# A change to a kernel

A Trainium2 kernel in Tile for eight cores. Each change is traced through the code before it is run; then its result is given, and at the end why.

## The inputs

From the reference program:

~~~python
kernel_name = 'mk_seq_postln_d1_jaxref_r4_5ff5ba'
~~~

The reference program's inputs, by name, type and shape, before any split over the cores:

~~~text
L0_attn_x: bfloat16 [4, 1024, 512]
L0_attn_wq: bfloat16 [512, 512]
L0_attn_bq: bfloat16 [512]
L0_attn_wk: bfloat16 [512, 512]
L0_attn_bk: bfloat16 [512]
L0_attn_wv: bfloat16 [512, 512]
L0_attn_bv: bfloat16 [512]
L0_attn_wo: bfloat16 [512, 512]
L0_attn_bo: bfloat16 [512]
L0_ffn_gate_w: bfloat16 [8, 512]
L0_ffn_w_gate: bfloat16 [8, 256, 512]
L0_ffn_w_up: bfloat16 [8, 256, 512]
L0_ffn_w_down: bfloat16 [8, 512, 256]
L0_ffn_sh_gate: bfloat16 [512, 512]
L0_ffn_sh_up: bfloat16 [512, 512]
L0_ffn_sh_down: bfloat16 [512, 512]
L0_ffn_se_gate_w: bfloat16 [1, 512]
~~~

## The kernel

This version passes the check below. Lines that stand in the diff are not repeated here, as marked.

~~~python
# ... lines 1 to 3 stand in the diff
from concourse.kernels.custom_comms.mesh import tile_mesh_allgather_device
BF = mybir.dt.bfloat16
F32 = mybir.dt.float32
ACT = mybir.ActivationFunctionType
# ... lines 8 to 14 stand in the diff
    nc = tc.nc
    out = outs[0]
    x = ins["L0_attn_x"][0]
    pid = nc.partition_id()
    half = pid % 2
    with (
        tc.sbuf_pool(name="w", bufs=1) as wp,
        tc.sbuf_pool(name="a", bufs=1) as ap_,
        tc.sbuf_pool(name="wk", bufs=2) as wk,
        tc.psum_pool(name="ps", bufs=2) as psS,
# ... lines 25 to 303 stand in the diff
~~~

## The check

Each version is built for the chip and then run in the instruction-level simulator with its race detector on. The run must end, and the outputs must be finite and agree with the reference within bounds. A version can fail by a data race, a semaphore race, a deadlock, NaN or inf, wrong values, a read of memory that it has not written, or a refusal by the build. The simulator fills memory that was never written with NaN and refuses most reads of bytes that still belong to an earlier tile. Tile gives a tile its slot at its first write; tiles of one tag take their slots in the order in which the code first writes them, while other ready work may be reordered; a deadlock over slots is found when the kernel is built. The race detector takes semaphore waits and drains, with what follows from them, as order. Queue order serves between TensorE's matmuls and transposes, except in the row-tile case below; on another engine it does not order a compute instruction's write after an earlier compute instruction's read, whatever the distance. It also counts as data races, when nothing orders them, two engines on one PSUM bank and 32-partition quadrant, reads included; two matmuls from different row tiles of one tiling mode into one bank and quadrant; and two Pool instructions in which different Q7 cores both read or both write the same 16 partitions, the cores being counted from each operand's start partition. A wait on an engine's compute instruction covers its earlier compute instructions. Most reads of SBUF or PSUM bytes last written under another tensor's name are refused, padding included.

## Change 1, to the kernel above

~~~diff
--- before.py
+++ after.py
@@ -1,3 +1,4 @@
+import struct
 import concourse.bass as bass
 import concourse.tile as tile
 from concourse import mybir
@@ -8,7 +9,9 @@
 OP = mybir.AluOpType
 AX = mybir.AxisListType
 S_C = 3.2
-EXP_BIAS = -10.0
+SHIFT0 = 10.0
+SAFE_LO, SAFE_HI = 1e29, 1e30
+MINUS1X2 = struct.unpack("<f", b"\x80\xbf\x80\xbf")[0]
 def input_shard_spec():
     return {"L0_attn_x": (("core_a", "core_b"), None, None)}
 def kernel(tc, ins, outs):
@@ -25,279 +28,436 @@
         tc.psum_pool(name="pm", bufs=2) as psM,
         tc.psum_pool(name="pv", bufs=1) as psV,
     ):
-        def mm():
-            return psM.tile([128, 512], F32, name="mm", tag="mm")
-        identf = wp.tile([128, 128], F32, name="identf")
-        ident = wp.tile([128, 128], BF, name="ident")
-        nc.gpsimd.memset(identf[:], 0.0)
-        nc.gpsimd.affine_select(out=identf[:], in_=identf[:], compare_op=OP.not_equal,
-                                fill=1.0, base=0, pattern=[[-1, 128]], channel_multiplier=1)
-        nc.vector.tensor_copy(ident[:], identf[:])
-        E = wp.tile([128, 128], BF, name="E")
-        nc.vector.memset(E[:], 0.0)
-        for src, dst in ((0, 32), (64, 96), (32, 0), (96, 64)):
-            nc.vector.memset(E[src:src + 32, dst:dst + 1], 1.0)
-        ones1 = wp.tile([1, 128], BF, name="ones1")
-        nc.vector.memset(ones1[:], 1.0)
-        mhalf = wp.tile([128, 1], F32, name="mhalf")
-        nc.vector.memset(mhalf[:], -0.5)
-        xT = ap_.tile([128, 4, 1024], BF, name="xT")
-        nc.sync.dma_start_transpose(out=xT[:], in_=x[:, :])
-        def loadT(name, src2d, k, rows):
-            t = wp.tile([128, k, rows], BF, name=name)
-            nc.sync.dma_start_transpose(out=t[:], in_=src2d)
-            return t
-        wqT = loadT("wqT", ins["L0_attn_wq"][:, :], 4, 512)
-        wkT = loadT("wkT", ins["L0_attn_wk"][:, :], 4, 512)
-        wvT = loadT("wvT", ins["L0_attn_wv"][:, :], 4, 512)
-        woT = loadT("woT", ins["L0_attn_wo"][:, :], 4, 512)
-        shgT = loadT("shgT", ins["L0_ffn_sh_gate"][:, :], 4, 512)
-        shuT = loadT("shuT", ins["L0_ffn_sh_up"][:, :], 4, 512)
-        shdT = loadT("shdT", ins["L0_ffn_sh_down"][:, :], 4, 512)
-        wgT = loadT("wgT", ins["L0_ffn_w_gate"][:, :, :].flatten_outer_dims(), 4, 2048)
-        wuT = loadT("wuT", ins["L0_ffn_w_up"][:, :, :].flatten_outer_dims(), 4, 2048)
-        wdT = loadT("wdT", ins["L0_ffn_w_down"][:, :, :].flatten_outer_dims(), 2, 4096)
-        bqT = wp.tile([128, 4], BF, name="bqT")
-        bvT = wp.tile([128, 4], BF, name="bvT")
-        with nc.allow_non_contiguous_dma(reason="512-element bias vectors"):
-            nc.gpsimd.dma_start(out=bqT[:], in_=ins["L0_attn_bq"][:].rearrange("(j p) -> p j", p=128))
-            nc.gpsimd.dma_start(out=bvT[:], in_=ins["L0_attn_bv"][:].rearrange("(j p) -> p j", p=128))
-        bo = wp.tile([1, 512], BF, name="bo")
-        nc.gpsimd.dma_start(out=bo[:], in_=ins["L0_attn_bo"][:].rearrange("(o c) -> o c", o=1))
-        g9 = wp.tile([9, 512], BF, name="g9")
-        nc.gpsimd.dma_start(out=g9[0:8, :], in_=ins["L0_ffn_gate_w"][:, :])
-        nc.gpsimd.dma_start(out=g9[8:9, :], in_=ins["L0_ffn_se_gate_w"][:, :])
-        xres = ap_.tile([128, 4, 512], BF, name="xres")
-        nc.sync.dma_start(out=xres[:], in_=x[bass.ds(half * 512, 512), :].rearrange("(j p) c -> p j c", p=128))
-        bqs = wp.tile([128, 4], F32, name="bqs")
-        nc.vector.tensor_copy(bqs[:], bqT[:])
-        xqT = ap_.tile([128, 4, 512], BF, name="xqT")
-        nc.vector.tensor_copy(xqT[:], xT[:, :, bass.ds(half * 512, 512)])
-        RS = 1.0 / 32.0 ** 0.5
-        QA = ap_.tile([128, 4, 512], BF, name="QA")
-        QB = ap_.tile([128, 4, 512], BF, name="QB")
-        KA = ap_.tile([128, 4, 1024], BF, name="KA")
-        KB = ap_.tile([128, 4, 1024], BF, name="KB")
-        V = ap_.tile([128, 8, 16, 33], BF, name="V")
-        nc.gpsimd.memset(V[:], 1.0)
-        ksum = ap_.tile([128, 4, 2], F32, name="ksum")
-        kmean = ap_.tile([128, 4], F32, name="kmean")
-        kss = ap_.tile([128, 4], F32, name="kss")
-        for j in range(4):
-            kt_ = wk.tile([128, 1024], BF, name="kraw")
-            for hh in range(2):
+        with tc.block(name="main", schedule_with_timeline_sim=True):
+            def mm():
+                return psM.tile([128, 512], F32, name="mm", tag="mm")
+            def loadT(name, src2d, k, rows):
+                t = wp.tile([128, k, rows], BF, name=name)
+                nc.sync.dma_start_transpose(out=t[:], in_=src2d)
+                return t
+            xT = ap_.tile([128, 4, 1024], BF, name="xT")
+            x_own = x[bass.ds(half * 512, 512), :]
+            x_oth = x[bass.ds((1 - half) * 512, 512), :]
+            wqT = loadT("wqT", ins["L0_attn_wq"][:, :], 4, 512)
+            nc.sync.dma_start_transpose(out=xT[:, :, 0:512], in_=x_own)
+            wkT = loadT("wkT", ins["L0_attn_wk"][:, :], 4, 512)
+            nc.sync.dma_start_transpose(out=xT[:, :, 512:1024], in_=x_oth)
+            wvT = loadT("wvT", ins["L0_attn_wv"][:, :], 4, 512)
+            woT = loadT("woT", ins["L0_attn_wo"][:, :], 4, 512)
+            shgT = loadT("shgT", ins["L0_ffn_sh_gate"][:, :], 4, 512)
+            shuT = loadT("shuT", ins["L0_ffn_sh_up"][:, :], 4, 512)
+            shdT = loadT("shdT", ins["L0_ffn_sh_down"][:, :], 4, 512)
+            wgT = loadT("wgT", ins["L0_ffn_w_gate"][:, :, :].flatten_outer_dims(), 4, 2048)
+            wuT = loadT("wuT", ins["L0_ffn_w_up"][:, :, :].flatten_outer_dims(), 4, 2048)
+            wdT = loadT("wdT", ins["L0_ffn_w_down"][:, :, :].flatten_outer_dims(), 2, 4096)
+            bqT = wp.tile([128, 4], BF, name="bqT")
+            bvT = wp.tile([128, 4], BF, name="bvT")
+            with nc.allow_non_contiguous_dma(reason="512-element bias vectors"):
+                nc.gpsimd.dma_start(out=bqT[:], in_=ins["L0_attn_bq"][:].rearrange("(j p) -> p j", p=128))
+                nc.gpsimd.dma_start(out=bvT[:], in_=ins["L0_attn_bv"][:].rearrange("(j p) -> p j", p=128))
+            bo = wp.tile([1, 512], BF, name="bo")
+            nc.gpsimd.dma_start(out=bo[:], in_=ins["L0_attn_bo"][:].rearrange("(o c) -> o c", o=1))
+            g9 = wp.tile([9, 512], BF, name="g9")
+            nc.gpsimd.dma_start(out=g9[0:8, :], in_=ins["L0_ffn_gate_w"][:, :])
+            nc.gpsimd.dma_start(out=g9[8:9, :], in_=ins["L0_ffn_se_gate_w"][:, :])
+            xres = ap_.tile([128, 4, 512], BF, name="xres")
+            nc.sync.dma_start(out=xres[:], in_=x_own.rearrange("(j p) c -> p j c", p=128))
+            QA = ap_.tile([128, 4, 512], BF, name="QA")
+            QB = ap_.tile([128, 4, 512], BF, name="QB")
+            KA = ap_.tile([128, 4, 1024], BF, name="KA")
+            KB = ap_.tile([128, 4, 1024], BF, name="KB")
+            V = ap_.tile([128, 8, 16, 33], BF, name="V")
+            warm = wp.tile([128, 1], F32, name="warm")
+            nc.vector.memset(warm[:], 0.0)
+            nc.scalar.activation(out=warm[:], in_=warm[:], func=ACT.Exp)
+            mhalf = wp.tile([128, 1], F32, name="mhalf")
+            nc.vector.memset(mhalf[:], -0.5)
+            E = wp.tile([128, 128], BF, name="E")
+            nc.vector.memset(E[:], 0.0)
+            for src, dst in ((0, 32), (64, 96), (32, 0), (96, 64)):
+                nc.vector.memset(E[src:src + 32, dst:dst + 1], S_C * S_C / 256.0)
+            nc.vector.memset(V[:, :, :, 32:33], 1.0)
+            for j0, j1 in ((0, 1), (1, 4)):
+                for t, eng in ((KA, nc.vector), (KB, nc.gpsimd)):
+                    for r in (32, 96):
+                        eng.memset(t[r:r + 1, j0:j1, :].bitcast(F32), MINUS1X2)
+            onesq = wp.tile([128, 128], BF, name="onesq")
+            nc.vector.memset(onesq[:], 1.0)
+            ones1 = wp.tile([1, 128], BF, name="ones1")
+            nc.vector.memset(ones1[:], 1.0)
+            identf = wp.tile([128, 128], F32, name="identf")
+            ident = wp.tile([128, 128], BF, name="ident")
+            nc.gpsimd.memset(identf[:], 0.0)
+            nc.gpsimd.affine_select(out=identf[:], in_=identf[:], compare_op=OP.not_equal,
+                                    fill=1.0, base=0, pattern=[[-1, 128]], channel_multiplier=1)
+            nc.vector.tensor_copy(ident[:], identf[:])
+            RS = 1.0 / 32.0 ** 0.5
+            bqs = wp.tile([128, 4], F32, name="bqs")
+            nc.vector.tensor_scalar(out=bqs[:], in0=bqT[:], scalar1=RS, scalar2=None, op0=OP.mult)
+            ksum = ap_.tile([128, 4, 2], F32, name="ksum")
+            kneg = ap_.tile([128, 4], F32, name="kneg")
+            kss = ap_.tile([128, 4], F32, name="kss")
+            Ejs, qsqs = {}, {}
+            wz = wp.tile([128, 512], BF, name="wz")
+            nc.vector.memset(wz[:], 0.0)
+            pw = mm()
+            for _ in range(14):
+                nc.tensor.matmul(pw[:], lhsT=wz[:, 0:128], rhs=wz[:], start=True, stop=True)
+            def k_proj(j):
+                kr = wk.tile([128, 1024], BF, name="kraw")
+                for hh in range(2):
+                    p = mm()
+                    for c in range(4):
+                        nc.tensor.matmul(p[:], lhsT=wkT[:, c, j * 128:(j + 1) * 128],
+                                         rhs=xT[:, c, hh * 512:(hh + 1) * 512],
+                                         start=(c == 0), stop=(c == 3))
+                    nc.scalar.activation(out=kr[:, hh * 512:(hh + 1) * 512], in_=p[:], func=ACT.Identity,
+                                         accum_out=ksum[:, j, hh:hh + 1])
+                nc.vector.tensor_scalar(out=kneg[:, j:j + 1], in0=ksum[:, j, 0:1], scalar1=ksum[:, j, 1:2],
+                                        scalar2=-1.0 / 1024, op0=OP.add, op1=OP.mult)
+                sqj = wk.tile([128, 256], BF, name="sqj")
+                nc.scalar.activation(out=sqj[:], in_=kr[:, 0:256], func=ACT.Square,
+                                     bias=kneg[:, j:j + 1], accum_out=kss[:, j:j + 1])
+                Ej = wk.tile([128, 128], BF, name="Ej")
+                nc.vector.tensor_scalar(out=Ej[:], in0=E[:], scalar1=kss[:, j:j + 1], scalar2=None, op0=OP.mult)
+                for eng, dst, do, so in ((nc.vector, KA, 0, 0), (nc.vector, KA, 64, 64),
+                                         (nc.vector, KB, 0, 32), (nc.vector, KB, 64, 96)):
+                    eng.tensor_scalar(out=dst[do:do + 32, j, :], in0=kr[so:so + 32, :],
+                                      scalar1=kneg[so:so + 32, j:j + 1], scalar2=None, op0=OP.add)
+                Ejs[j] = Ej
+            def k_shift(j):
+                p2 = mm()
+                nc.tensor.matmul(p2[:], lhsT=Ejs.pop(j)[:], rhs=qsqs.pop(j)[:], start=True, stop=True)
+                sh = wk.tile([128, 512], F32, name="sh")
+                nc.vector.tensor_scalar(out=sh[:].bitcast(mybir.dt.int32), in0=p2[:].bitcast(mybir.dt.int32),
+                                        scalar1=0.5, scalar2=float(0x1FBD1DF5), op0=OP.mult, op1=OP.add)
+                for dst, do, so in ((QA, 32, 32), (QA, 96, 96), (QB, 32, 0), (QB, 96, 64)):
+                    nc.vector.tensor_scalar(out=dst[do:do + 1, j, :], in0=sh[so:so + 1, :], scalar1=SHIFT0,
+                                            scalar2=None, op0=OP.add)
+            def q_proj(j):
                 p = mm()
                 for c in range(4):
-                    nc.tensor.matmul(p[:], lhsT=wkT[:, c, j * 128:(j + 1) * 128],
-                                     rhs=xT[:, c, hh * 512:(hh + 1) * 512],
+                    nc.tensor.matmul(p[:], lhsT=wqT[:, c, j * 128:(j + 1) * 128], rhs=xT[:, c, 0:512],
                                      start=(c == 0), stop=(c == 3))
-                nc.scalar.activation(out=kt_[:, hh * 512:(hh + 1) * 512], in_=p[:], func=ACT.Identity,
-                                     accum_out=ksum[:, j, hh:hh + 1])
-            nc.vector.tensor_scalar(out=kmean[:, j:j + 1], in0=ksum[:, j, 0:1], scalar1=ksum[:, j, 1:2],
-                                    scalar2=1.0 / 1024, op0=OP.add, op1=OP.mult)
-            for dst, do, so in ((KB, 0, 32), (KB, 64, 96), (KA, 0, 0), (KA, 64, 64)):
-                nc.vector.tensor_scalar(out=dst[do:do + 32, j, :], in0=kt_[so:so + 32, :],
-                                        scalar1=kmean[so:so + 32, j:j + 1], scalar2=None, op0=OP.subtract)
-            sqj = wk.tile([128, 256], BF, name="sqj")
-            nc.scalar.activation(out=sqj[:], in_=kt_[:, 0:256], func=ACT.Square,
-                                 accum_out=kss[:, j:j + 1])
-        for t in (KA, KB):
-            for r in (32, 96):
-                nc.gpsimd.memset(t[r:r + 1, :, :], -1.0)
-        kvar = ap_.tile([128, 4], F32, name="kvar")
-        kvb = ap_.tile([128, 4], BF, name="kvb")
-        nc.vector.tensor_tensor(out=kvar[:], in0=kmean[:], in1=kmean[:], op=OP.mult)
-        nc.vector.tensor_scalar(out=kss[:], in0=kss[:], scalar1=1.0 / 256, scalar2=None, op0=OP.mult)
-        nc.vector.tensor_tensor(out=kvar[:], in0=kss[:], in1=kvar[:], op=OP.subtract)
-        nc.vector.tensor_scalar(out=kvb[:], in0=kvar[:], scalar1=0.0, scalar2=None, op0=OP.max)
-        pvr = mm()
-        nc.tensor.matmul(pvr[:, 0:4], lhsT=E[:], rhs=kvb[:], start=True, stop=True)
-        sscale = ap_.tile([128, 4], F32, name="sscale")
-        nc.vector.tensor_scalar(out=sscale[:], in0=pvr[:, 0:4], scalar1=S_C * S_C / 32.0, scalar2=1e-20,
-                                op0=OP.mult, op1=OP.max)
-        shiftT = ap_.tile([128, 4, 512], BF, name="shiftT")
-        for j in range(4):
-            p = mm()
-            for c in range(4):
-                nc.tensor.matmul(p[:], lhsT=wqT[:, c, j * 128:(j + 1) * 128], rhs=xqT[:, c, :],
-                                 start=(c == 0), stop=(c == 3))
-            qr = wk.tile([128, 512], BF, name="qraw")
-            nc.vector.tensor_scalar(out=qr[:], in0=p[:], scalar1=bqs[:, j:j + 1], scalar2=RS,
-                                    op0=OP.add, op1=OP.mult)
-            qsq = wk.tile([128, 512], BF, name="qsq")
-            nc.vector.tensor_tensor(out=qsq[:], in0=qr[:], in1=qr[:], op=OP.mult)
-            for dst, do, so in ((QA, 0, 0), (QA, 64, 64), (QB, 0, 32), (QB, 64, 96)):
-                nc.vector.tensor_copy(dst[do:do + 32, j, :], qr[so:so + 32, :])
-            p2 = mm()
-            nc.tensor.matmul(p2[:], lhsT=E[:], rhs=qsq[:], start=True, stop=True)
-            nc.scalar.activation(out=shiftT[:, j, :], in_=p2[:], func=ACT.Sqrt, scale=sscale[:, j:j + 1])
-        for dst, do, so in ((QA, 32, 32), (QA, 96, 96), (QB, 32, 0), (QB, 96, 64)):
-            nc.vector.tensor_copy(dst[do:do + 1, :, :], shiftT[so:so + 1, :, :])
-        for kt in range(8):
-            p = mm()
-            for c in range(4):
-                nc.tensor.matmul(p[:], lhsT=xT[:, c, kt * 128:(kt + 1) * 128], rhs=wvT[:, c, :],
-                                 start=(c == 0), stop=(c == 3))
-            nc.vector.tensor_copy(V[:, kt, :, 0:32], p[:].rearrange("p (h d) -> p h d", d=32))
-        p = mm()
-        for c in range(4):
-            nc.tensor.matmul(p[:], lhsT=bvT[:, c:c + 1].to_broadcast([128, 128]), rhs=woT[:, c, :],
-                             start=(c == 0), stop=False)
-        nc.tensor.matmul(p[:], lhsT=ones1[:], rhs=bo[:], start=False, stop=True)
-        bob = ap_.tile([128, 512], F32, name="bob")
-        nc.vector.tensor_copy(bob[:], p[:])
-        xresb = ap_.tile([128, 4, 512], BF, name="xresb")
-        for j in range(4):
-            nc.gpsimd.tensor_tensor(out=xresb[:, j, :], in0=xres[:, j, :], in1=bob[:], op=OP.add)
-        gT = wp.tile([128, 4, 9], BF, name="gT")
-        pg = psM.tile([128, 4, 16], BF, name="pg", tag="mm")
-        for c in range(4):
-            nc.tensor.transpose(pg[:, c, 0:9], g9[:, c * 128:(c + 1) * 128], ident[0:9, 0:9])
-        nc.vector.tensor_copy(gT[:], pg[:, :, 0:9])
-        of = out[:, :, :].flatten_outer_dims().rearrange("(r q p) c -> p q r c", q=4, p=128)
-        def attention(q):
-            ctx = wk.tile([128, 16, 32], BF, name="ctx")
-            for ab, (QX, KX) in enumerate(((QA, KA), (QB, KB))):
-                pv = psV.tile([128, 8, 33], F32, name="pvacc", tag="pvacc")
-                first = True
+                qr = wk.tile([128, 512], BF, name="qraw", bufs=4)
+                nc.scalar.activation(out=qr[:], in_=p[:], func=ACT.Identity, bias=bqs[:, j:j + 1], scale=RS)
+                qsq = wk.tile([128, 512], BF, name="qsq", bufs=4)
+                nc.vector.tensor_tensor(out=qsq[:], in0=qr[:], in1=qr[:], op=OP.mult)
+                qsqs[j] = qsq
+                for dst, do, so in ((QA, 0, 0), (QA, 64, 64), (QB, 0, 32), (QB, 64, 96)):
+                    nc.gpsimd.tensor_copy(dst[do:do + 32, j, :], qr[so:so + 32, :])
+            def v_proj(kt, eng):
+                p = mm()
+                for c in range(4):
+                    nc.tensor.matmul(p[:], lhsT=xT[:, c, kt * 128:(kt + 1) * 128], rhs=wvT[:, c, :],
+                                     start=(c == 0), stop=(c == 3))
+                src_ = p[:].rearrange("p (h d) -> p h d", d=32)
+                if eng == "act":
+                    nc.scalar.copy(V[:, kt, :, 0:32], src_)
+                else:
+                    nc.vector.tensor_copy(V[:, kt, :, 0:32], src_)
+            xresb = ap_.tile([128, 4, 512], BF, name="xresb")
+            gT = wp.tile([128, 4, 9], BF, name="gT")
+            def late_setup():
+                p = mm()
+                for c in range(4):
+                    nc.tensor.matmul(p[:], lhsT=bvT[:, c:c + 1].to_broadcast([128, 128]), rhs=woT[:, c, :],
+                                     start=(c == 0), stop=False)
+                nc.tensor.matmul(p[:], lhsT=ones1[:], rhs=bo[:], start=False, stop=True)
+                bob = ap_.tile([128, 512], F32, name="bob")
+                nc.vector.tensor_copy(bob[:], p[:])
                 for j in range(4):
-                    for kh in range(2):
-                        s = psS.tile([128, 2, 4, 128], F32, name="s", tag="s")
+                    nc.gpsimd.tensor_tensor(out=xresb[:, j, :], in0=xres[:, j, :], in1=bob[:], op=OP.add)
+                pg = psM.tile([128, 4, 16], BF, name="pg", tag="mm")
+                for c in range(4):
+                    nc.tensor.transpose(pg[:, c, 0:9], g9[:, c * 128:(c + 1) * 128], ident[0:9, 0:9])
+                nc.vector.tensor_copy(gT[:], pg[:, :, 0:9])
+            of = out[:, :, :].flatten_outer_dims().rearrange("(r q p) c -> p q r c", q=4, p=128)
+            ctxs = {}
+            pending = []
+            pvs = {}
+            rcs = ap_.tile([128, 4, 16], F32, name="rcs")
+            def a_qk(q, j, ab):
+                QX, KX = ((QA, KA), (QB, KB))[ab]
+                Ps = []
+                for kh in range(2):
+                    s = psS.tile([128, 2, 4, 128], F32, name="s", tag="s")
+                    for k4 in range(4):
+                        kt = kh * 4 + k4
+                        for hd in range(2):
+                            nc.tensor.matmul(
+                                s[:, hd, k4, :],
+                                lhsT=KX[64 * hd:64 * hd + 33, j, kt * 128:(kt + 1) * 128],
+                                rhs=QX[64 * hd:64 * hd + 33, j, q * 128:(q + 1) * 128],
+                                start=True, stop=True)
+                    P = wk.tile([128, 2, 4, 128], BF, name="P", bufs=6)
+                    nc.scalar.activation(out=P[:], in_=s[:], func=ACT.Exp)
+                    Ps.append(P)
+                pending.append((q, j, ab, Ps))
+            def a_pv():
+                q, j, ab, Ps = pending.pop(0)
+                pair = j // 2
+                if j % 2 == 0 and ab == 0:
+                    pvs[0] = psV.tile([128, 8, 33], F32, name="pvacc", tag="pvacc")
+                pv = pvs[0]
+                for kh in range(2):
+                    for hd in range(2):
+                        head = 4 * j + ab + 2 * hd
                         for k4 in range(4):
                             kt = kh * 4 + k4
-                            for hd in range(2):
-                                nc.tensor.matmul(
-                                    s[:, hd, k4, :],
-                                    lhsT=KX[64 * hd:64 * hd + 33, j, kt * 128:(kt + 1) * 128],
-                                    rhs=QX[64 * hd:64 * hd + 33, j, q * 128:(q + 1) * 128],
-                                    start=True, stop=True)
-                        P = wk.tile([128, 2, 4, 128], BF, name="P", bufs=4)
-                        nc.scalar.activation(out=P[:], in_=s[:], func=ACT.Exp, bias=ebias[:])
+                            nc.tensor.matmul(pv[:, head - 8 * pair, :], lhsT=Ps[kh][:, hd, k4, :],
+                                             rhs=V[:, kt, head, :],
+                                             start=(j % 2 == 0 and ab == 0 and kh == 0 and hd == 0 and k4 == 0),
+                                             stop=(kt == 7), skip_group_check=True)
+                if j % 2 == 1 and ab == 1:
+                    if pair == 0:
+                        ctxs[q] = wk.tile([128, 16, 32], BF, name="ctx", bufs=3)
+                    rc = rcs[:, q, 8 * pair:8 * pair + 8]
+                    nc.vector.reciprocal(rc, pv[:, :, 32])
+                    nc.vector.tensor_tensor(
+                        out=ctxs[q][:, 8 * pair:8 * pair + 8, :], in0=pv[:, :, 0:32],
+                        in1=rc.unsqueeze(2).to_broadcast([128, 8, 32]), op=OP.mult)
+            def layernorm(dst, src):
+                st = wk.tile([128, nc.vector.BN_STATS_DIM], F32, name="st")
+                nc.vector.bn_stats(out=st[:], in_=src)
+                mv = wk.tile([128, nc.vector.BN_AGGR_DIM], F32, name="mv")
+                nc.vector.bn_aggr(out=mv[:], in_=st[:])
+                rs = wk.tile([128, 1], F32, name="rs")
+                nc.vector.tensor_scalar(out=rs[:], in0=mv[:, 1:2], scalar1=1e-5, scalar2=None, op0=OP.add)
+                nc.gpsimd.tensor_tensor(out=rs[:], in0=rs[:], in1=mhalf[:], op=OP.pow)
+                nc.vector.tensor_scalar(out=dst, in0=src, scalar1=mv[:, 0:1], scalar2=rs[:],
+                                        op0=OP.subtract, op1=OP.mult)
+            def transpose4(src):
+                pt = psM.tile([128, 4, 128], BF, name="pt", tag="mm")
+                for c in range(4):
+                    nc.tensor.transpose(pt[:, c, :], src[:, c * 128:(c + 1) * 128], ident[:])
+                t = wk.tile([128, 4, 128], BF, name="tT", bufs=4)
+                nc.vector.tensor_copy(t[:], pt[:])
+                return t
+            def ffn_head(q, st):
+                cT = transpose4(ctxs.pop(q)[:].rearrange("p h d -> p (h d)"))
+                yield
+                po = mm()
+                for c in range(4):
+                    nc.tensor.matmul(po[:], lhsT=cT[:, c, :], rhs=woT[:, c, :], start=(c == 0), stop=(c == 3))
+                x1 = wk.tile([128, 512], F32, name="x1")
+                nc.vector.tensor_tensor(out=x1[:], in0=po[:], in1=xresb[:, q, :], op=OP.add)
+                x2 = wk.tile([128, 512], BF, name="x2")
+                layernorm(x2[:], x1[:])
+                yield
+                x2T = transpose4(x2[:])
+                yield
+                pr = mm()
+                for c in range(4):
+                    nc.tensor.matmul(pr[:, 0:9], lhsT=x2T[:, c, :], rhs=gT[:, c, :], start=(c == 0), stop=(c == 3))
+                sc = wk.tile([128, 9], F32, name="sc")
+                nc.vector.tensor_copy(sc[:], pr[:, 0:9])
+                top = wk.tile([128, 8], F32, name="top")
+                nc.vector.max(top[:], sc[:, 0:8])
+                nm = wk.tile([128, 1], F32, name="nm")
+                nc.vector.tensor_scalar(out=nm[:], in0=top[:, 0:1], scalar1=-1.0, scalar2=None, op0=OP.mult)
+                ex = wk.tile([128, 8], F32, name="ex")
+                nc.scalar.activation(out=ex[:], in_=sc[:, 0:8], func=ACT.Exp, bias=nm[:])
+                sg = wk.tile([128, 1], F32, name="sg")
+                nc.scalar.activation(out=sg[:], in_=sc[:, 8:9], func=ACT.Tanh, scale=0.5)
+                exm = wk.tile([128, 8], F32, name="exm")
+                ssum = wk.tile([128, 1], F32, name="ssum")
+                nc.vector.scalar_tensor_tensor(out=exm[:], in0=sc[:, 0:8], scalar=top[:, 1:2], in1=ex[:],
+                                               op0=OP.is_ge, op1=OP.mult, accum_out=ssum[:])
+                nc.vector.reciprocal(ssum[:], ssum[:])
+                comb = wk.tile([128, 9], BF, name="comb")
+                nc.vector.tensor_scalar(out=comb[:, 0:8], in0=exm[:], scalar1=ssum[:], scalar2=0.5,
+                                        op0=OP.mult, op1=OP.mult)
+                nc.vector.tensor_scalar(out=comb[:, 8:9], in0=sg[:], scalar1=0.25, scalar2=0.25,
+                                        op0=OP.mult, op1=OP.add)
+                st["x2"], st["x2T"], st["comb"] = x2, x2T, comb
+                yield
+                combB = wk.tile([128, 9, 128], BF, name="combB")
+                for g0, n in ((5, 4), (1, 4), (0, 1)):
+                    pb = mm()
+                    for e in range(n):
+                        nc.tensor.matmul(pb[:, e * 128:(e + 1) * 128],
+                                         lhsT=comb[:, g0 + e:g0 + e + 1].to_broadcast([128, 128]),
+                                         rhs=ident[:], start=(e == 0), stop=(e == n - 1), skip_group_check=True)
+                    nc.vector.tensor_copy(combB[:, g0:g0 + n, :],
+                                          pb[:, 0:n * 128].rearrange("p (e t) -> p e t", t=128))
+                st["combB"] = combB
+            def ffn_groups(q, st):
+                x2T, combB = st["x2T"], st["combB"]
+                y = psV.tile([128, 512], F32, name="y", tag="y")
+                groups = [(8, 0), (8, 1)] + [(e, 0) for e in range(7, -1, -1)]
+                hs = []
+                def down(i, last):
+                    e, k, h = hs[i]
+                    for ht in range(2):
+                        rhs = wdT[:, ht, e * 512:(e + 1) * 512] if e < 8 else shdT[:, 2 * k + ht, :]
+                        nc.tensor.matmul(y[:], lhsT=h[:, ht, :], rhs=rhs,
+                                         start=(i == 0 and ht == 0), stop=(last and ht == 1))
+                for i, (e, k) in enumerate(groups):
+                    gu = psM.tile([128, 2, 2, 128], F32, name="gu", tag="mm")
+                    for w, src in enumerate((wgT, wuT) if e < 8 else (shgT, shuT)):
+                        base = e * 256 if e < 8 else k * 256
+                        for ht in range(2):
+                            for c in range(4):
+                                nc.tensor.matmul(gu[:, w, ht, :],
+                                                 lhsT=src[:, c, base + ht * 128: base + (ht + 1) * 128],
+                                                 rhs=x2T[:, c, :], start=(w == 0 and c == 0 and ht == 0),
+                                                 stop=(c == 3), skip_group_check=True)
+                    th = wk.tile([128, 2, 128], BF, name="th", bufs=3)
+                    nc.scalar.activation(out=th[:], in_=gu[:, 0], func=ACT.Tanh, scale=0.5)
+                    a = wk.tile([128, 2, 128], BF, name="a_", bufs=3)
+                    nc.vector.scalar_tensor_tensor(out=a[:], in0=th[:], scalar=1.0, in1=gu[:, 0],
+                                                   op0=OP.add, op1=OP.mult)
+                    b = wk.tile([128, 2, 128], BF, name="b_", bufs=3)
+                    nc.vector.tensor_tensor(out=b[:], in0=a[:], in1=gu[:, 1], op=OP.mult)
+                    h = wk.tile([128, 2, 128], BF, name="h_", bufs=3)
+                    nc.vector.tensor_tensor(out=h[:], in0=b[:],
+                                            in1=combB[:, e:e + 1, :].to_broadcast([128, 2, 128]), op=OP.mult)
+                    hs.append((e, k, h))
+                    if i > 0:
+                        down(i - 1, False)
+                    yield
+                down(len(groups) - 1, True)
+                z = wk.tile([128, 512], F32, name="z")
+                nc.vector.tensor_tensor(out=z[:], in0=y[:], in1=st["x2"][:], op=OP.add)
+                mine = wk.tile([128, 512], BF, name="mine")
+                layernorm(mine[:], z[:])
+                every = wk.tile([128, 8, 512], BF, name="every")
+                tile_mesh_allgather_device(tc, every[:], mine[:], "R p f -> S p R f",
+                                           replica_groups=[list(range(8))])
+                nc.sync.dma_start(out=of[:, q], in_=every[:])
+            def V2(*kts):
+                for kt in kts:
+                    v_proj(kt, "act" if kt % 2 else "dve")
+            for j in range(4):
+                q_proj(j)
+            k_proj(0)
+            V2(0, 1)
+            k_shift(0)
+            V2(2, 3, 4)
+            astep = [0]
+            def A():
+                n = astep[0]
+                if n >= 32:
+                    if pending:
+                        a_pv()
+                    return False
+                astep[0] += 1
+                q, r = divmod(n, 8)
+                a_qk(q, r // 2, r % 2)
+                return True
+            A()
+            V2(5, 6, 7)
+            A()
+            k_proj(1)
+            a_pv()
+            k_shift(1)
+            a_pv()
+            k_proj(2)
+            A()
+            k_shift(2)
+            A()
+            a_pv()
+            k_proj(3)
+            a_pv()
+            k_shift(3)
+            A()
+            for _ in range(3):
+                A()
+                a_pv()
+            late_setup()
+            def check_rows():
+                ok1 = ap_.tile([128, 64], F32, name="ok1")
+                okc = ap_.tile([128, 1], F32, name="okc")
+                r = rcs[:].rearrange("p q h -> p (q h)")
+                nc.vector.tensor_scalar(out=ok1[:], in0=r, scalar1=SAFE_LO, scalar2=None, op0=OP.is_ge)
+                nc.vector.scalar_tensor_tensor(out=ok1[:], in0=r, scalar=SAFE_HI, in1=ok1[:],
+                                               op0=OP.is_le, op1=OP.mult, accum_out=okc[:])
+                okb = ap_.tile([128, 1], BF, name="okb")
+                nc.vector.tensor_scalar(out=okb[:], in0=okc[:], scalar1=63.5, scalar2=None, op0=OP.is_ge)
+                p = mm()
+                nc.tensor.matmul(p[:, 0:1], lhsT=onesq[:], rhs=okb[:], start=True, stop=True)
+                oks = ap_.tile([128, 16], BF, name="oks")
+                nc.vector.tensor_scalar(out=oks[:], in0=p[:, 0:1].to_broadcast([128, 16]), scalar1=127.5,
+                                        scalar2=None, op0=OP.is_ge)
+                oka = ap_.tile([128, 8, 16], BF, name="oka")
+                tile_mesh_allgather_device(tc, oka[:], oks[:], "R p f -> S p R f",
+                                           replica_groups=[list(range(8))])
+                okf = ap_.tile([1, 1], F32, name="okf")
+                nc.vector.reduce_sum(out=okf[:], in_=oka[0:1, :, 0], axis=AX.X)
+                oki = ap_.tile([1, 1], mybir.dt.int32, name="oki")
+                nc.vector.tensor_copy(oki[:], okf[:])
+                return oki
+            sts = [{} for _ in range(4)]
+            heads = [ffn_head(q, sts[q]) for q in range(4)]
+            groups = [ffn_groups(q, sts[q]) for q in range(4)]
+            def go(gens):
+                while gens:
+                    try:
+                        next(gens[0])
+                        return True
+                    except StopIteration:
+                        gens.pop(0)
+                        return True
+                return False
+            hq, gq, gopen = [], [], 0
+            credit = 0.0
+            n = 0
+            oki = None
+            while len(groups) or gq or hq:
+                step = astep[0]
+                more = A()
+                if n >= 1 and n % 8 == 1 and heads:
+                    hq.append(heads.pop(0))
+                if go(hq) is False and len(sts) and len(heads) + len(groups) < 8:
+                    pass
+                credit += 1.3
+                if n % 8 == 7 and groups and n > 0:
+                    gq.append(groups.pop(0))
+                if credit >= 1 and gq:
+                    go(gq)
+                    credit -= 1
+                if pending and (len(pending) > 1 or not more):
+                    a_pv()
+                while credit >= 1 and gq:
+                    go(gq)
+                    credit -= 1
+                if not gq:
+                    credit = min(credit, 1.0)
+                n += 1
+                if not more and not pending and oki is None:
+                    oki = check_rows()
+        nok = nc.values_load(oki[0:1, 0:1], min_val=0, max_val=8)
+        with tc.If(nok < 8):
+            for t in (QA, QB):
+                for r in (32, 96):
+                    nc.vector.memset(t[r:r + 1, :, :], 0.0)
+            for q in range(4):
+                for j in range(4):
+                    for ab, (QX, KX) in enumerate(((QA, KA), (QB, KB))):
+                        sel = wk.tile([128, 128], BF, name="sel")
+                        nc.vector.memset(sel[:], 0.0)
                         for hd in range(2):
-                            head = 4 * j + ab + 2 * hd
-                            for k4 in range(4):
-                                kt = kh * 4 + k4
-                                nc.tensor.matmul(pv[:, 2 * j + hd, :], lhsT=P[:, hd, k4, :],
-                                                 rhs=V[:, kt, head, :], start=first,
-                                                 stop=(kt == 7), skip_group_check=True)
-                                first = False
-                rc = wk.tile([128, 8, 1], F32, name="rc")
-                nc.vector.reciprocal(rc[:], pv[:, :, 32:33])
-                nc.vector.tensor_tensor(
-                    out=ctx[:].rearrange("p (s t) d -> p s t d", t=2)[:, :, ab, :],
-                    in0=pv[:, :, 0:32], in1=rc[:].to_broadcast([128, 8, 32]), op=OP.mult)
-            return ctx
-        ebias = wp.tile([128, 1], F32, name="ebias")
-        nc.vector.memset(ebias[:], EXP_BIAS)
-        def layernorm(dst, src):
-            st = wk.tile([128, nc.vector.BN_STATS_DIM], F32, name="st")
-            nc.vector.bn_stats(out=st[:], in_=src)
-            mv = wk.tile([128, nc.vector.BN_AGGR_DIM], F32, name="mv")
-            nc.vector.bn_aggr(out=mv[:], in_=st[:])
-            rs = wk.tile([128, 1], F32, name="rs")
-            nc.gpsimd.tensor_scalar(out=rs[:], in0=mv[:, 1:2], scalar1=1e-5, scalar2=None, op0=OP.add)
-            nc.gpsimd.tensor_tensor(out=rs[:], in0=rs[:], in1=mhalf[:], op=OP.pow)
-            nc.vector.tensor_scalar(out=dst, in0=src, scalar1=mv[:, 0:1], scalar2=rs[:],
-                                    op0=OP.subtract, op1=OP.mult)
-        def transpose4(src):
-            pt = psM.tile([128, 4, 128], BF, name="pt", tag="mm")
-            for c in range(4):
-                nc.tensor.transpose(pt[:, c, :], src[:, c * 128:(c + 1) * 128], ident[:])
-            t = wk.tile([128, 4, 128], BF, name="tT")
-            nc.vector.tensor_copy(t[:], pt[:])
-            return t
-        def ffn(q, ctx):
-            cT = transpose4(ctx[:].rearrange("p h d -> p (h d)"))
-            po = mm()
-            for c in range(4):
-                nc.tensor.matmul(po[:], lhsT=cT[:, c, :], rhs=woT[:, c, :], start=(c == 0), stop=(c == 3))
-            x1 = wk.tile([128, 512], F32, name="x1")
-            nc.vector.tensor_tensor(out=x1[:], in0=po[:], in1=xresb[:, q, :], op=OP.add)
-            x2 = wk.tile([128, 512], BF, name="x2")
-            layernorm(x2[:], x1[:])
-            x2T = transpose4(x2[:])
-            pr = mm()
-            for c in range(4):
-                nc.tensor.matmul(pr[:, 0:9], lhsT=x2T[:, c, :], rhs=gT[:, c, :], start=(c == 0), stop=(c == 3))
-            sc = wk.tile([128, 9], F32, name="sc")
-            nc.vector.tensor_copy(sc[:], pr[:, 0:9])
-            top = wk.tile([128, 8], F32, name="top")
-            nc.vector.max(top[:], sc[:, 0:8])
-            nm = wk.tile([128, 1], F32, name="nm")
-            nc.vector.tensor_scalar(out=nm[:], in0=top[:, 0:1], scalar1=-1.0, scalar2=None, op0=OP.mult)
-            ex = wk.tile([128, 8], F32, name="ex")
-            nc.scalar.activation(out=ex[:], in_=sc[:, 0:8], func=ACT.Exp, bias=nm[:])
-            sg = wk.tile([128, 1], F32, name="sg")
-            nc.scalar.activation(out=sg[:], in_=sc[:, 8:9], func=ACT.Tanh, scale=0.5)
-            exm = wk.tile([128, 8], F32, name="exm")
-            ssum = wk.tile([128, 1], F32, name="ssum")
-            nc.vector.scalar_tensor_tensor(out=exm[:], in0=sc[:, 0:8], scalar=top[:, 1:2], in1=ex[:],
-                                           op0=OP.is_ge, op1=OP.mult, accum_out=ssum[:])
-            nc.vector.reciprocal(ssum[:], ssum[:])
-            comb = wk.tile([128, 9], BF, name="comb")
-            nc.vector.tensor_scalar(out=comb[:, 0:8], in0=exm[:], scalar1=ssum[:], scalar2=0.5,
-                                    op0=OP.mult, op1=OP.mult)
-            nc.vector.tensor_scalar(out=comb[:, 8:9], in0=sg[:], scalar1=0.25, scalar2=0.25,
-                                    op0=OP.mult, op1=OP.add)
-            combB = wk.tile([128, 9, 128], BF, name="combB")
-            for g0, n in ((0, 4), (4, 4), (8, 1)):
-                pb = mm()
-                for e in range(n):
-                    nc.tensor.matmul(pb[:, e * 128:(e + 1) * 128],
-                                     lhsT=comb[:, g0 + e:g0 + e + 1].to_broadcast([128, 128]),
-                                     rhs=ident[:], start=(e == 0), stop=(e == n - 1), skip_group_check=True)
-                nc.vector.tensor_copy(combB[:, g0:g0 + n, :],
-                                      pb[:, 0:n * 128].rearrange("p (e t) -> p e t", t=128))
-            y = psV.tile([128, 512], F32, name="y", tag="y")
-            for g in range(5):
-                ps_g, ps_u = mm(), mm()
-                for w_, ps, sw in ((wgT, ps_g, shgT), (wuT, ps_u, shuT)):
-                    src = w_ if g < 4 else sw
-                    base = g * 512 if g < 4 else 0
-                    for ht in range(4):
-                        for c in range(4):
-                            nc.tensor.matmul(ps[:, ht * 128:(ht + 1) * 128],
-                                             lhsT=src[:, c, base + ht * 128: base + (ht + 1) * 128],
-                                             rhs=x2T[:, c, :], start=(c == 0 and ht == 0), stop=(c == 3),
-                                             skip_group_check=True)
-                th = wk.tile([128, 512], BF, name="th")
-                nc.scalar.activation(out=th[:], in_=ps_g[:], func=ACT.Tanh, scale=0.5)
-                a = wk.tile([128, 512], BF, name="a_")
-                nc.vector.scalar_tensor_tensor(out=a[:], in0=th[:], scalar=1.0, in1=ps_g[:],
-                                               op0=OP.add, op1=OP.mult)
-                b = wk.tile([128, 512], BF, name="b_")
-                nc.vector.tensor_tensor(out=b[:], in0=a[:], in1=ps_u[:], op=OP.mult)
-                h = wk.tile([128, 4, 128], BF, name="h_")
-                if g < 4:
-                    nc.vector.tensor_tensor(
-                        out=h[:].rearrange("p (e t) q -> p e t q", t=2),
-                        in0=b[:].rearrange("p (e t q) -> p e t q", t=2, q=128),
-                        in1=combB[:, 2 * g:2 * g + 2, :].unsqueeze(2).to_broadcast([128, 2, 2, 128]),
-                        op=OP.mult)
-                else:
-                    nc.vector.tensor_tensor(
-                        out=h[:], in0=b[:].rearrange("p (t q) -> p t q", q=128),
-                        in1=combB[:, 8:9, :].to_broadcast([128, 4, 128]), op=OP.mult)
-                for ht in range(4):
-                    if g < 4:
-                        e = 2 * g + ht // 2
-                        rhs = wdT[:, ht % 2, e * 512:(e + 1) * 512]
-                    else:
-                        rhs = shdT[:, ht, :]
-                    nc.tensor.matmul(y[:], lhsT=h[:, ht, :], rhs=rhs,
-                                     start=(g == 0 and ht == 0), stop=(g == 4 and ht == 3))
-            z = wk.tile([128, 512], F32, name="z")
-            nc.vector.tensor_tensor(out=z[:], in0=y[:], in1=x2[:], op=OP.add)
-            mine = wk.tile([128, 512], BF, name="mine")
-            layernorm(mine[:], z[:])
-            every = wk.tile([128, 8, 512], BF, name="every")
-            tile_mesh_allgather_device(tc, every[:], mine[:], "R p f -> S p R f",
-                                       replica_groups=[list(range(8))])
-            nc.sync.dma_start(out=of[:, q], in_=every[:])
-        prev = None
-        for q in range(4):
-            ctx = attention(q)
-            if prev is not None:
-                ffn(q - 1, prev)
-            prev = ctx
-        ffn(3, prev)
+                            mx = wk.tile([128, 2], F32, name="mx")
+                            for kh in range(2):
+                                p = mm()
+                                nc.tensor.matmul(p[:], lhsT=QX[64 * hd:64 * hd + 33, j, q * 128:(q + 1) * 128],
+                                                 rhs=KX[64 * hd:64 * hd + 33, j, kh * 512:(kh + 1) * 512],
+                                                 start=True, stop=True)
+                                nc.vector.reduce_max(out=mx[:, kh:kh + 1], in_=p[:], axis=AX.X)
+                            col = 64 * hd + 32
+                            nc.vector.tensor_tensor(out=sel[:, col:col + 1], in0=mx[:, 0:1], in1=mx[:, 1:2],
+                                                    op=OP.max)
+                        p = mm()
+                        nc.tensor.matmul(p[:, 0:128], lhsT=sel[:], rhs=ident[:], start=True, stop=True)
+                        for r in (32, 96):
+                            nc.vector.tensor_copy(QX[r:r + 1, j, q * 128:(q + 1) * 128], p[r:r + 1, 0:128])
+            for q in range(4):
+                for n in range(8):
+                    a_qk(q, n // 2, n % 2)
+                    a_pv()
+                st = {}
+                for _ in ffn_head(q, st):
+                    pass
+                for _ in ffn_groups(q, st):
+                    pass
~~~

### Trace

1. Hunks in the diff's order.
 - Hunk 1: adds `import struct`.
 - Hunk 2: replaces `EXP_BIAS` by `SHIFT0 = 10.0`, and adds `SAFE_LO`, `SAFE_HI` and `MINUS1X2`.
 - Hunk 3, setup: wraps the body in `tc.block`; xT arrives as two transposing DMAs, own half first; `xqT`, `shiftT`, `kvar` and `sscale` go; `warm`, `wz`, `onesq`, `kneg`, `Ej`, `sh` and `rcs` come.
 - Hunk 3, attention: split into `a_qk` and `a_pv` with `pending`; pvacc now holds heads 8·pair to 8·pair+7; P takes 6 buffers.
 - Hunk 3, FFN: becomes generators; gu is one mm bank, [128,2,2,128] F32.
 - Hunk 3, end: `check_rows`, `values_load` and a `tc.If` that recomputes attention and the FFN.

2. Is the packed constant right? `struct.unpack("<f", b"\x80\xbf\x80\xbf")` is the word 0xBF80BF80, two bf16 values of -1.0. It covers rows 32 and 96 of KA and KB for j 0, then 1 to 3. The projection writes rows 0–31 and 64–95, so the partitions are disjoint and every row that the 33-row matmuls read has a writer.

3. Does the key order stay consistent? Columns 0–511 of xT are the own half and 512–1023 the other. K takes `xT[:, c, hh * 512:...]`, V takes `xT[:, c, kt * 128:...]`, and Q takes columns 0–511. Softmax does not depend on key order, and K and V share it. Residual `xres` comes from `x_own`. All transposes are on the sync queue, one stream.

4. The shift. `kneg` is minus the mean; the Square with `bias=kneg` accumulates 256 times the variance. E holds S_C²/256, so `Ej` gives S_C²·Σ var·q². The int32 line halves the bit pattern and adds 0x1FBD1DF5, an approximate square root; an input of 0 gives a tiny positive float. QA row 32 takes sh row 32 (source 0), QB row 32 takes sh row 0 (source 32), matching the E pairs. The same rounded shift serves a whole softmax row, so it cancels. The exponent no longer has a bias, because `scalar1=SHIFT0` adds 10 here. V's ones column is now set by `V[:, :, :, 32:33]`.

5. Q scaling: `bqs` is bq·RS and the activation computes RS·p + bqs, equal to the old form. The Pool copies from qr take SBUF only, 32 partitions each; all use the first two cores counted from the operand's start, so among these copies no two different cores meet on the same 16 partitions.

6. PSUM space: s is 4096 bytes, two banks, twice: 4. mm two, pvacc one, y one: 8 in all. `s[:, hd]` fills one bank per hd, so the row tiles at 0 and 64 write different banks.

7. pvacc flags. Start is set only for even j, ab 0, kh 0, hd 0, k4 0. By the Trainium skill on PSUM, first_mm clears bits over the whole bank and quadrants written, and later matmuls overwrite clear bits and add to set ones. Head 4j+ab+2hd minus 8·pair runs 0 to 7 for j 0 and 1. Each column starts clear and accumulates over kt 0–7. The gu flags work likewise, with start on w 0, ht 0, c 0.

8. Schedule by hand. Eight A calls precede the loop and seven a_pv calls drain steps 0–6. At n=0, step 8 is queued and step 7 popped, so ctx 0 is ready; n=1 starts head 0. At n=24 `astep` is 32, A pops step 31, `check_rows` runs after all of rcs is written, and n=25 starts head 3. Group 0 enters at n=7 and ends at n=14 after 11 calls, before head 2 at n=17 needs a third x2 or combB. Its final call issues the last down before z reads y. h_ has 3 slots and down uses i-1. No slot cycle appears.

9. SBUF space, with small tiles padded to 32 bytes.
 - wp: weights 77,824 plus 4,864 = 82,688.
 - ap: 51,456 plus 1,024 = 52,480.
 - wk: large tags 77,312 (every 16,384, P 12,288, combB 4,608, gu chain 6,144, qraw and qsq 8,192, the rest 29,696) plus 832 small = 78,144.
 - Sum: 213,312.
 The Trainium skill's SBUF page gives about 208 KiB usable; taken literally that is 212,992, so the padded sum is 320 bytes over. Without padding the sum is near 212,600 and fits. The earlier version sums to about 205,056. The limit is stated as approximate, and the gather helper's own space is not printed, so this stays an open risk of refusal, not a proof.

10. Guard thresholds. rc is 1 over a sum of about 1024 exponentials lowered by 10 plus about 3.2 deviations: nowhere near 1e29 to 1e30. `okc` is therefore 0, nok is 0, and `tc.If(nok < 8)` is taken on every core. Would that give wrong values? The fallback must be right, so it is traced next. All cores gather the same eight flags, so they branch together.

11. Fallback. Rows 32 and 96 of QA and QB are zeroed, so scores are unshifted. For each q, j, ab and hd the two 512-key maxima go to `sel[:, 64 * hd + 32]`. `lhsT=sel, rhs=ident` gives p[r, q] = sel[q, r], copied to row r of QX. The largest exponent is about 0, so sums are finite and positive. sel is cleared by memset and mx is fully written before the max. Each mm tile is one bank, so hd 0 and hd 1 row tiles never share one undrained.

12. The rerun: `a_qk`, `a_pv`, head and groups for each q, with pending and ctxs empty at entry. `of[:, q]` is written a second time after the block; Tile orders that overwrite. How the gather helper behaves inside a conditional is in code left out.

13. Weighing. Values hold on the main path and on the fallback that the thresholds force. That forcing looks like an exercise of the fallback on an otherwise buildable kernel, which weakens the space concern but does not remove it. Ranked risks are a refusal for space in step 9, then the gather under `tc.If`. The riskiest new access is the rewrite of QX rows 32 and 96, closed by `nc.vector.tensor_copy(QX[r:r + 1, j, ...], p[r:r + 1, 0:128])` with Tile's tracking. The forecast leans to a pass, with a narrow margin.

Verdict before the run: it passes the check (chance of passing: 56 in 100).

### Result

The version was refused by the build.

~~~text
ValueError: Not enough space for pool "wk" with 76.3125 kb per partition, max_allocated=0 in MemoryType.SB. There was 75.84375 kb per partition left
Pool allocated at kernel.py:34
~~~

## Trying a fix

Step 9 found it: its 78,144 bytes for "wk" are the message's 76.3125 kb, against 75.84375 kb left, 480 bytes short. The setup-only `bob` occupies 2,048 bytes of `ap_` throughout; sharing tag "x1", idle until the first head, frees them without shrinking any pipeline buffer.

~~~diff
--- before.py
+++ after.py
@@ -165,5 +165,5 @@
                                      start=(c == 0), stop=False)
                 nc.tensor.matmul(p[:], lhsT=ones1[:], rhs=bo[:], start=False, stop=True)
-                bob = ap_.tile([128, 512], F32, name="bob")
+                bob = wk.tile([128, 512], F32, name="bob", tag="x1")
                 nc.vector.tensor_copy(bob[:], p[:])
                 for j in range(4):
~~~

Tag x1 already has two slots of 2,048 bytes, so wk stays at 76.3125 kb while 77.84375 kb is left: 1,568 bytes spare. `late_setup` writes bob before any x1; the second x1 waits only for the four Pool adds, which need no x1, so no slot cycle forms. The gather inside `tc.If`, whose helper is not printed, remains the main hidden risk. Chance of passing: 70 in 100.

The patched version passed the check.

The run confirms that the build accepts the pools and that the check passes, the gather under `tc.If` included; the patched version was not run on a chip. The patch cures the fault for the check by freeing real space. It keeps every part of the change. It gives up a little possible overlap: an x1 tile that reuses bob's slot must wait for the Pool adds. No other pool needs mending.

## Why change 1 failed

Rule: all SBUF pools open together, with their tiles padded, must fit in what the build has left per partition. The message's remainder, added to step 9's totals for `wp` and `ap_`, implies a limit of 212,832 bytes, 160 below the 212,992 taken from the SBUF page; where those 160 go is not shown. Before the change the sum of about 205,056 left some 7,776 bytes of room, which the new tiles and deeper buffers used up.

On a chip. The build refuses this version, so no program exists and nothing reaches a chip.

The trace in hindsight. Step 9 held the deciding number and did not use it. Its three pool sums are right to the byte, and their total was already 320 over the approximate limit.

The step then softened this with "Without padding the sum is near 212,600 and fits". That unpadded sum was beside the point, since the padded request is exactly what the build reported. It also left room for "approximate" to mean space above 208 KiB, with nothing to support that direction.

Step 13 then leaned to a pass because the thresholds looked like an exercise of the fallback "on an otherwise buildable kernel". Intent says nothing about space, and a total over the printed limit should have settled the forecast as a refusal by the build. The second risk it ranked, the gather under `tc.If`, also stands in the patched version, which passed.

To carry over. When a change raises `bufs` or adds tiles, add up every SBUF pool open at the same time with the padding included. Treat a total above 208 KiB per partition as a refusal, without relying on unpadded sizes or on slack in an approximate limit. A total just under 208 KiB is not safe either: the limit implied here was 160 bytes lower.
